# A change to a kernel

A Trainium2 kernel in raw Bass. Each change is traced through the code before it is run; then its result is given, and at the end why.

## The inputs

From the reference program:

~~~python
kernel_name = 'mk_decoder_preln_d1_seqx_r8_0a4958'
~~~

The reference program's inputs, by name, type and shape:

~~~text
x: float32 [8, 56, 128]
ctx_1024: float32 [8, 1500, 128]
mask_BxS2xS_ik0: int32 [8, 1500, 56]
L0_attn_W1q: float32 [128, 128]
L0_attn_b1q: float32 [128]
L0_attn_W2q: float32 [128, 128]
L0_attn_b2q: float32 [128]
L0_attn_W1k: float32 [128, 128]
L0_attn_b1k: float32 [128]
L0_attn_W2k: float32 [128, 128]
L0_attn_b2k: float32 [128]
L0_attn_W1v: float32 [128, 128]
L0_attn_b1v: float32 [128]
L0_attn_W2v: float32 [128, 128]
L0_attn_b2v: float32 [128]
L0_attn_ln_w: float32 [128]
L0_attn_ln_b: float32 [128]
L0_xattn_ln_w: float32 [128]
L0_xattn_ln_b: float32 [128]
L0_xattn_Wq: float32 [128, 512]
L0_xattn_Wkv: float32 [128, 1024]
L0_xattn_Wout: float32 [512, 128]
L0_ffn_gate_w: float32 [128, 8]
L0_ffn_w1: float32 [8, 128, 512]
L0_ffn_w3: float32 [8, 128, 512]
L0_ffn_w2: float32 [8, 512, 128]
~~~

## The kernel

This version passes the check below. Parts that the changes do not touch are left out, as marked.

~~~python
from contextlib import ExitStack
import numpy as np
import concourse.bass as bass
from concourse import mybir
ALU = mybir.AluOpType
ACT = mybir.ActivationFunctionType
AX = mybir.AxisListType
F32 = mybir.dt.float32
F16 = mybir.dt.float16
BF16 = mybir.dt.bfloat16
F32R = mybir.dt.float32r
I32 = mybir.dt.int32
U32 = mybir.dt.uint32
BATCH, SEQ, C = 8, 56, 128
NV = 1500
NB = 4
TB = BATCH * SEQ // NB
NT = BATCH * SEQ
H, DH = 8, 64
KS = 5
GT = 16
GB = TB // GT
G = NB * GB
GR = GT * KS
E, F = 8, 512
FC = F // 128
NCH = E * FC
WS = 6
EARLY = 6
FIRST_LATE = 10
PIECES = 8
PW = 3 * F // PIECES
NS = 4
NH = 6
LAG = 6
BEHIND = 3
U3 = 2
EPS = 1e-5
SCORE_SCALE = float((128.0 * 256.0) ** 0.5)
CG = 6
CHUNKS = [(a, min(a + CG, G)) for a in range(0, G, CG)]
QG = 4
QUADS = G // QG
HALVES = [(0, 2), (2, len(CHUNKS))]
def decoder_layer(nc, x, ctx_rows, mask, w_attn, cols, rows, w_x, w_gate, w_ffn, consts, out):
    with ExitStack() as stack:
        def sb(name, shape, dt=F32):
            return stack.enter_context(nc.sbuf_tensor(name, shape, dt))
        def sem(name):
            return stack.enter_context(nc.semaphore(name))
        bank = [stack.enter_context(nc.psum_tensor(f"bank{i}", [128, 512], F32)) for i in range(8)]
        col = sb("col", [128, 7])
        gate = sb("gate", [C, E])
        gate_hi = sb("gate_hi", [C, E], F32R)
        gate_lo = sb("gate_lo", [C, E], F32R)
        raw = sb("raw", [128, 2, 3 * F])
        cst = sb("cst", [128, 128 + TB + GT + NB + E])
        sel = sb("sel", [2 * E, E, 128], F32R)
        zeros = sb("zeros", [128, NT], BF16)
        unused = sb("unused", [128, 4])
        ident = cst[:, 0:128]
        causal = cst[0:TB, 128:128 + TB]
        own = cst[:, 128 + TB:128 + TB + GT]
        row_base = cst[0:TB, 128 + TB + GT:128 + TB + GT + NB]
        expert_no = cst[0:TB, 128 + TB + GT + NB:128 + TB + GT + NB + E]
        top = sb("top", [TB, NB, 8])
        top16 = sb("top16", [TB, NB, KS], F16)
        rep16 = sb("rep16", [TB, GB, H, GT], F16)
        row_idx = sb("row_idx", [TB, NB, KS], I32)
        keyrep = sb("keyrep", [128, GB, NB, KS])
        valid = sb("valid", [128, G, KS])
        vbias = sb("vbias", [128, G, KS])
        mhalf = sb("mhalf", [TB, NB])
        euler = sb("euler", [TB, NB])
        stats = sb("stats", [TB, NB, 6])
        mv = sb("mv", [TB, NB, 2])
        ve = sb("ve", [TB, NB])
        rstd = sb("rstd", [TB, NB])
        std = sb("std", [TB, NB])
        eps_of = sb("eps_of", [TB, 2])
        xn = sb("xn", [TB, NB, C])
        xnT = sb("xnT", [C, NT])
        on = sb("on", [TB, NB, C])
        xb = sb("xb", [TB, NB, C])
        x1 = sb("x1", [TB, NB, C])
        x2 = xb
        y_out = x1
        aw = sb("aw", [C, H, C])
        mw = sb("mw", [C, H, C])
# ... lines 90 to 115 left out
        with ExitStack() as later:
            sil, gated, hw = (later.enter_context(nc.sbuf_tensor(name, [128, NS, NT], F32))
                              for name in ("sil", "gated", "hw"))
            hh, hl = (later.enter_context(nc.sbuf_tensor(name, [128, NH, NT], F32R)) for name in ("hh", "hl"))
            wb = later.enter_context(nc.sbuf_tensor("wb", [128, 2, NT], F32))
# ... lines 121 to 130 left out
        with ExitStack() as early:
            def sb_early(name, shape, dt=F32):
                return early.enter_context(nc.sbuf_tensor(name, shape, dt))
# ... lines 134 to 137 left out
            hid = sb_early("hid", [C, 3, NT])
            x_tok = sb_early("x_tok", [TB, NB, C])
            row = sb_early("row", [TB, 3, C])
            qT = sb_early("qT", [C, NT])
# ... lines 142 to 146 left out
        x_in = sem("x_in")
        cst_in = sem("cst_in")
        wa_in = sem("wa_in")
        col_in = sem("col_in")
# ... lines 151 to 161 left out
        keyw_ready = sem("keyw_ready")
        small_ready = sem("small_ready")
        key_ready = sem("key_ready")
        top_ready = sem("top_ready")
        top16_ready = sem("top16_ready")
        idx_ready = sem("idx_ready")
# ... lines 168 to 174 left out
        var_ready = sem("var_ready")
        mv_ready = sem("mv_ready")
        std_ready = sem("std_ready")
        rstd_ready = sem("rstd_ready")
        xn_ready = sem("xn_ready")
        xnT_ps = sem("xnT_ps")
        xnT_ready = sem("xnT_ready")
# ... lines 182 to 234 left out
        BX = [bank[0], bank[1], bank[4], bank[5]]
        BG = [bank[6], bank[7], bank[6], bank[7], bank[6], bank[7], bank[7]]
        BS = [bank[0], bank[1], bank[4], bank[5], bank[2]]
        BA = [bank[3], bank[6]]
        BC = [bank[7], bank[0]]
        BO = [bank[1], bank[4], bank[5], bank[2]]
        BT = [bank[1], bank[3], bank[6], bank[5]]
        UP1 = [bank[0], bank[3], bank[6]]
        UP3 = [bank[7], bank[2], bank[5]]
        Y = bank[1]
        def spread_weights(eng, q):
            return eng.tensor_tensor(attx[:, q * QG:(q + 1) * QG, :, :],
                                     attn[:, q * QG:(q + 1) * QG, :].unsqueeze(3)
                                     .broadcast_to([128, QG, KS, GT]),
                                     own.unsqueeze(1).unsqueeze(1).broadcast_to([128, QG, KS, GT]), ALU.mult)
        FILL = 15
        EARLY_TOKENS = slice(0, (NB - 1) * TB)
        LATE_TOKENS = slice((NB - 1) * TB, NT)
        QUERIES_BY_DVE = [5, 7]
        SPREAD_BY_POOL = [1, 2, 5, 6]
        SPLIT_BY_ACT = [2, 3, 4, 5]
        CONTEXT_BY_ACT = [0, 1, 2, 5]
        def wait_context(eng, q):
            by_act = sum(p <= q for p in CONTEXT_BY_ACT)
            eng.wait_ge(cx_act, by_act)
            if q + 1 > by_act:
                eng.wait_ge(cx_dve, q + 1 - by_act)
        def context_by_head(copy, q):
            t0, t1 = q * QG * GT, (q + 1) * QG * GT
            return copy(cxT[:, :, t0:t1].rearrange("p h (g t) -> p g h t", t=GT),
                        BC[q % 2][:, :].rearrange("p (g h t) -> p g h t", h=H, t=GT))
        WHOLE = [(0, 3 * F)]
        HALVES_OF_WEIGHTS = [(0, 3 * F // 2), (3 * F // 2, 3 * F)]
        PARTS = [(p * PW, (p + 1) * PW) for p in range(PIECES)]
        def late_piece(i):
            n = i - FIRST_LATE
            return (EARLY + n // PIECES, n % PIECES) if 0 <= n < (E - EARLY) * PIECES else None
        def weights_beside(i):
            if i == FC:
                return 1
            return i // FC + 1 if i > FC and i % FC == FC - 1 and i // FC + 1 < E else 0
        def lo_count(e):
            return e + 1 + (e >= 4) if e < EARLY else EARLY + 1 + (e - EARLY + 1) * PIECES
        block = stack.enter_context(nc.Block())
        @block.sync
        def _(sp):
            sp.dma_start(x_tok[:, :, :], x.rearrange("(b p) c -> p b c", p=TB)).then_inc(x_in, 16)
            sp.dma_start(mask_sb[:, 0, :], mask[0]).then_inc(mask_in[0], 16)
            sp.dma_start(wa[:, :, :], w_attn).then_inc(wa_in, 16)
            sp.dma_start(mask_sb[:, 1, :], mask[1]).then_inc(mask_in[1], 16)
            sp.dma_start(wx[:, :, :, :], w_x).then_inc(wx_in, 16)
            for b in range(2, NB):
                sp.dma_start(mask_sb[:, b, :], mask[b]).then_inc(mask_in[b], 16)
            sp.dma_start(gate[:, :], w_gate).then_inc(gate_in, 16)
            for e in range(E):
                if e < 2:
                    sp.wait_ge(rows_in[e], 16 * KS)
                if e >= 2:
                    sp.wait_ge(wlo_ready, lo_count(e - 2))
                sp.dma_start(raw[:, e % 2, :], w_ffn[e]).then_inc(raw_in[e], 16)
            for n in range(2):
                sp.wait_ge(y_ready, n + 1)
                sp.dma_start(out.rearrange("(b p) c -> p b c", p=TB)[:, 2 * n:2 * n + 2, :],
                             y_out[:, 2 * n:2 * n + 2, :]).then_inc(y_stored, 16)
            sp.wait_ge(y_stored, 32)
        @block.gpsimd
        def _(pool):
            pool.memset(mhalf[:, :], -0.5)
            pool.memset(euler[:, :], float(np.e))
            pool.memset(eps_of[:, 0:1], EPS)
            pool.memset(eps_of[:, 1:2], EPS * EPS).then_inc(small_ready, 1)
            pool.iota(key_w[:, :], [[-1, NV]], base=NV, channel_multiplier=0,
                      allow_small_or_imprecise_dtypes=True).then_inc(keyw_ready, 1)
            def rsqrt(n, b0=0, b1=NB):
                if n == 0:
                    pool.wait_ge(small_ready, 1)
                pool.wait_ge(var_ready, n + 1)
                pool.tensor_tensor(rstd[:, b0:b1], ve[:, b0:b1], mhalf[:, b0:b1],
                                   ALU.pow).then_inc(rstd_ready, 1)
            rsqrt(0)
            pool.wait_ge(x_in, 16)
            pool.wait_ge(row_in, 16)
            pool.tensor_tensor(xb[:, :, :], x_tok[:, :, :], row[:, 2, :].unsqueeze(1).broadcast_to([TB, NB, C]),
                               ALU.add).then_inc(xb_ready, 1)
            pool.wait_ge(cst_in, 16)
            pool.tensor_tensor(sel[:, :, :], ident[0:2 * E, 0:E].unsqueeze(2).broadcast_to([2 * E, E, 128]),
                               ident[0:2 * E, E:2 * E].unsqueeze(2).broadcast_to([2 * E, E, 128]),
                               ALU.add).then_inc(sel_ready, 1)
            for j in range(NB * KS):
                b, k = j // KS, j % KS
                if k == 0:
                    pool.wait_ge(idx_ready, b + 1)
                pool.indirect_dma_start(
                    out=vt[:, b, k, :], out_offset=None, in_=ctx_rows,
                    in_offset=bass.IndirectOffsetOnAxis(ap=row_idx[:, b, k:k + 1], axis=0),
                ).then_inc(rows_in[b], 16)
            def split_low(e, p, a, z):
                if e in SPLIT_BY_ACT:
                    pool.wait_ge(whi_act, SPLIT_BY_ACT.index(e) + 1)
                else:
                    pool.wait_ge(whi_dve, e + 1 if e < EARLY else EARLY - len(SPLIT_BY_ACT) + (e - EARLY) * PIECES + p + 1)
                pool.tensor_tensor(wlo[:, e % WS, a:z], raw[:, e % 2, a:z],
                                   whi[:, e % WS, a:z].bitcast(F32), ALU.subtract).then_inc(wlo_ready, 1)
            split_low(0, 0, *WHOLE[0])
            for q in SPREAD_BY_POOL[0:2]:
                pool.wait_ge(attn_ready, 1)
                spread_weights(pool, q).then_inc(attx_pool, 1)
            split_low(1, 0, *WHOLE[0])
            for q in SPREAD_BY_POOL[2:4]:
                pool.wait_ge(attn_ready, 2)
                spread_weights(pool, q).then_inc(attx_pool, 1)
            split_low(2, 0, *WHOLE[0])
            rsqrt(1, 0, 1)
            split_low(3, 0, *WHOLE[0])
            rsqrt(2, 1, 2)
            rsqrt(3, 2, 3)
            split_low(4, 0, *HALVES_OF_WEIGHTS[0])
            rsqrt(4, 3, 4)
            split_low(4, 0, *HALVES_OF_WEIGHTS[1])
            pool.wait_ge(ld_ready, 1)
            pool.tensor_tensor(le[:, :], euler[:, :], ld[:, :], ALU.pow).then_inc(le_ready, 1)
            split_low(5, 0, *WHOLE[0])
            for i in range(NCH - 1):
                e = i // FC
                pool.wait_ge(wb_ready, e + 1)
                if i >= NS:
                    pool.wait_ge(hl_ready, i - NS + 1)
                pool.wait_ge(gated_ready, i + 1)
                pool.tensor_tensor(hw[:, i % NS, :], gated[:, i % NS, :], wb[:, e % 2, :],
                                   ALU.mult).then_inc(hw_ready, 1)
                if late_piece(i):
                    split_low(*late_piece(i), *PARTS[late_piece(i)[1]])
        @block.scalar
        def _(act):
            act.dma_start(cst[:, :], consts).then_inc(cst_in, 16)
            act.dma_start(col[:, :], cols).then_inc(col_in, 16)
            act.dma_start(row[:, :, :], rows.partition_broadcast(TB)).then_inc(row_in, 16)
            act.wait_ge(zeros_ready, 1)
            act.activation(unused[:, 0:1], zeros[:, 0:1], ACT.Gelu)
            act.wait_ge(cst_in, 16)
            act.copy(rep16[:, :, :, :], ident[0:TB, 0:TB].rearrange("p (i t) -> p i t", t=GT).unsqueeze(2)
                     .broadcast_to([TB, GB, H, GT])).then_inc(act_small, 1)
            act.wait_ge(col_in, 16)
            act.wait_ge(xnT_ps, 1)
            act.copy(xnT[:, :], bank[0][:, 0:NT]).then_inc(xnT_ready, 1)
            for n in range(3):
                act.wait_ge(h_ps, n + 1)
                act.activation(hid[:, n, :], bank[1 + n][:, 0:NT], ACT.Gelu,
                               bias=col[:, n:n + 1]).then_inc(hid_ready, 1)
            for n, dst in enumerate([qT, kT]):
                act.wait_ge(qkv_ps, n + 1)
                act.activation(dst[:, :], bank[4 + n][:, 0:NT], ACT.Identity,
                               bias=col[:, 3 + n:4 + n]).then_inc(qk_ready, 1)
            act.activation(unused[:, 2:3], zeros[:, 0:1], ACT.Sqrt)
            act.wait_ge(small_ready, 1)
            def head_weights(n):
                act.wait_ge(wh_ps, n + 1)
                act.mul((aw if n < 2 else mw)[:, n % 2:H:2, :],
                        bank[4 + n % 2][:, :].rearrange("p (j c) -> p j c", c=C),
                        DH ** -0.5 if n < 2 else 1.0).then_inc(wh_ready, 1)
            def deviation(n, scale):
                act.wait_ge(mv_ready, n + 1)
                act.activation(std[:, :], mv[:, :, 1], ACT.Sqrt, bias=eps_of[:, n:n + 1],
                               scale=scale).then_inc(std_ready, 1)
            head_weights(0)
            head_weights(1)
            deviation(0, 1.0)
            head_weights(2)
            head_weights(3)
            def rows_channels_first(b):
                for i, (k0, k1) in enumerate([(0, 4), (4, KS)]):
                    act.wait_ge(vgT_ps, 2 * b + i + 1)
                    act.copy(vgT[:, b * GB:(b + 1) * GB, k0:k1, :].rearrange("p g k t -> p k g t"),
                             bank[2 + i][:, 0:(k1 - k0) * TB].rearrange("p (k g t) -> p k g t", g=GB, t=GT)
                             ).then_inc(vgT_ready, 1)
            def rows_by_group(q):
                act.wait_ge(vg_ps, q + 1)
                act.copy(vg[:, q * QG:(q + 1) * QG, :].rearrange("p g c -> p (g c)"),
                         BG[q][0:GR, :]).then_inc(vg_ready, 1)
            rows_channels_first(0)
            rows_by_group(0)
            deviation(1, 1.0 + EPS)
            act.wait_ge(xnT_ps, 2)
            act.activation(xnT[:, :], bank[0][:, 0:NT], ACT.Identity, bias=col[:, 6:7],
                           scale=col[:, 5:6]).then_inc(xnT_ready, 1)
            rows_channels_first(1)
            for h in range(H):
                if h not in QUERIES_BY_DVE:
                    act.wait_ge(qp_ps, h + 1)
                    act.copy(qp[:, :, h, :], BX[h % 4][:, 0:NT].rearrange("p (g t) -> p g t", t=GT)
                             ).then_inc(qp_act, 1)
                if h in (1, 3):
                    rows_by_group((h + 1) // 2)
            rows_channels_first(2)
            act.activation(unused[:, 1:2], zeros[:, 0:1], ACT.Exp)
            rows_by_group(3)
            rows_channels_first(3)
            def exponentials(n):
                g0, g1 = CHUNKS[HALVES[n][0]][0], CHUNKS[HALVES[n][1] - 1][1]
                act.wait_ge(s3_ready, n + 1)
                act.activation(ex[:, g0:g1, :], s3[:, g0:g1, :], ACT.Exp).then_inc(ex_ready, 1)
            def weights_by_row(q):
                act.wait_ge(attT_ps, q + 1)
                act.copy(attT[:, q * QG:(q + 1) * QG, :].rearrange("p g r -> p (g r)"),
                         BA[q % 2][0:GR, :]).then_inc(attT_ready, 1)
            def context(q):
                act.wait_ge(cx_ps, q + 1)
                context_by_head(act.copy, q).then_inc(cx_act, 1)
            def split_high(e):
                act.wait_ge(raw_in[e], 16)
                act.copy(whi[:, e % WS, :], raw[:, e % 2, :]).then_inc(whi_act, 1)
            def tokens_high(b):
                act.wait_ge(xnT_ps, 3 + b)
                act.copy(xnh[:, b * TB:(b + 1) * TB], BT[b][:, 0:TB]).then_inc(xnh_ready, 1)
# ... lines 449 to 468 left out
            tokens_high(1)
            act.activation(unused[:, 3:4], zeros[:, 0:1], ACT.Silu)
            tokens_high(2)
            tokens_high(3)
            split_high(5)
            def weight_copy(e):
                act.wait_ge(wb_ps, e + 1)
                if e >= 2:
                    act.wait_ge(hw_ready, FC * (e - 1))
                act.copy(wb[:, e % 2, :], bank[4][:, 0:NT]).then_inc(wb_ready, 1)
            def silu(i):
                if i >= NS:
                    act.wait_ge(gated_ready, i - NS + 1)
                act.wait_ge(up_ps, 2 * i + 1)
                act.activation(sil[:, i % NS, :], UP1[i % 3][:, 0:NT], ACT.Silu).then_inc(sil_ready, 1)
            def hidden_high(i):
                if i >= NH:
                    act.wait_ge(down_done, i - NH + 1)
                if i < NCH - 1:
                    act.wait_ge(hw_ready, i + 1)
                else:
                    act.wait_ge(hw_last, 1)
                act.copy(hh[:, i % NH, :], hw[:, i % NS, :]).then_inc(hh_ready, 1)
# ... lines 492 to 505 left out
        def _(dve):
            chain = [0]
            def then(ins):
                chain[0] += 1
                ins.then_inc(dve_done, 1)
                dve.wait_ge(dve_done, chain[0])
            def mark_rows(b):
                if b == 0:
                    dve.wait_ge(keyw_ready, 1)
                dve.wait_ge(mask_in[b], 16)
                dve.scalar_tensor_tensor(out=key[:, b % 2, :], in0=mask_sb[:, b, :], scalar=0.0,
                                         in1=key_w[:, :], op0=ALU.not_equal,
                                         op1=ALU.mult).then_inc(key_ready, 1)
            def index_rows(b):
                dve.wait_ge(key_ready, b + 1)
                dve.max(top[:, b, :], key[:, b % 2, :]).then_inc(top_ready, 1)
                dve.wait_ge(top_ready, b + 1)
                dve.scalar_tensor_tensor(out=row_idx[:, b, :], in0=top[:, b, 0:KS], scalar=1.0,
                                         in1=row_base[:, b:b + 1].broadcast_to([TB, KS]), op0=ALU.max,
                                         op1=ALU.subtract, reverse1=True).then_inc(idx_ready, 1)
            def variance(src, b0=0, b1=NB, n=0):
                for b in range(b0, b1):
                    last = dve.bn_stats(stats[:, b, :], src[:, b, :])
                then(last)
                for b in range(b0, b1):
                    last = dve.bn_aggr(mv[:, b, :], stats[:, b, :])
                if n:
                    last.then_inc(mv_ready, 1)
                    dve.wait_ge(mv_ready, n)
                else:
                    then(last)
            def variance_eps(b0=0, b1=NB):
                dve.tensor_scalar(ve[:, b0:b1], mv[:, b0:b1, 1], EPS, None, ALU.add).then_inc(var_ready, 1)
            def normalise(dst, src, b0=0, b1=NB):
                for b in range(b0, b1):
                    last = dve.tensor_scalar(dst[:, b, :], src[:, b, :], mv[:, b, 0:1], rstd[:, b:b + 1],
                                             ALU.subtract, ALU.mult)
                return last
            def blocks(ap, n):
                return ap.unsqueeze(1).broadcast_to([ap.shape[0], n, ap.shape[1]])
            dve.memset(zeros[:, :], 0.0).then_inc(zeros_ready, 1)
            dve.wait_ge(x_in, 16)
            variance(x_tok)
            dve.wait_ge(cst_in, 16)
            variance_eps()
            dve.wait_ge(rstd_ready, 1)
            normalise(xn, x_tok).then_inc(xn_ready, 1)
            mark_rows(0)
            index_rows(0)
            mark_rows(1)
            index_rows(1)
            dve.wait_ge(row_in, 16)
            dve.wait_ge(qkv_ps, 3)
            dve.tensor_tensor(v_tok[:, :, :], bank[6][0:TB, :].rearrange("p (b c) -> p b c", b=NB),
                              blocks(row[:, 0, :], NB), ALU.add).then_inc(v_ready, 1)
            dve.wait_ge(s_ps, 1)
            dve.tensor_tensor(sT[:, :, :], bank[0][0:TB, 0:NB * TB].rearrange("p (b c) -> p b c", b=NB),
                              blocks(causal, NB), ALU.mult).then_inc(sT_ready, 1)
            mark_rows(2)
            dve.wait_ge(o_ps, 1)
            o_tok = bank[1][0:TB, :].rearrange("p (b c) -> p b c", b=NB)
            variance(o_tok, n=1)
            for b in range(NB):
                last = dve.scalar_tensor_tensor(out=on[:, b, :], in0=o_tok[:, b, :], scalar=mv[:, b, 0:1],
                                                in1=row[:, 1, :], op0=ALU.subtract, op1=ALU.mult)
            dve.wait_ge(std_ready, 1)
            then(dve.reciprocal(rstd[:, :], std[:, :]))
            dve.wait_ge(xb_ready, 1)
            for b in range(NB):
                last = dve.scalar_tensor_tensor(out=x1[:, b, :], in0=on[:, b, :], scalar=rstd[:, b:b + 1],
                                                in1=xb[:, b, :], op0=ALU.mult, op1=ALU.add)
            then(last)
            variance(x1, n=2)
            dve.wait_ge(std_ready, 2)
            then(dve.reciprocal(rstd[:, :], std[:, :]))
            normalise(xn, x1).then_inc(xn_ready, 1)
            index_rows(2)
            mark_rows(3)
            index_rows(3)
            dve.tensor_copy(top16[:, :, :], top[:, :, 0:KS]).then_inc(top16_ready, 1)
            def split_high(e, a, z):
                dve.wait_ge(raw_in[e], 16)
                if e >= WS:
                    dve.wait_ge(down_done, FC * (e - WS + 1))
                dve.tensor_copy(whi[:, e % WS, a:z], raw[:, e % 2, a:z]).then_inc(whi_dve, 1)
            dve.wait_ge(gate_in, 16)
            dve.tensor_copy(gate_hi[:, :], gate[:, :]).then_inc(gate_split, 1)
            dve.wait_ge(gate_split, 1)
            dve.tensor_tensor(gate_lo[:, :], gate[:, :], gate_hi[:, :].bitcast(F32),
                              ALU.subtract).then_inc(gate_split, 1)
            for h in QUERIES_BY_DVE:
                dve.wait_ge(qp_ps, h + 1)
                dve.tensor_copy(qp[:, :, h, :], BX[h % 4][:, 0:NT].rearrange("p (g t) -> p g t", t=GT)
                                ).then_inc(qp_dve, 1)
                if h == 5:
                    dve.wait_ge(keyrep_ps, 1)
                    dve.tensor_copy(keyrep[:, :, :, :].rearrange("p i b k -> p (i b k)"),
                                    bank[6][:, 0:GB * NB * KS]).then_inc(keyrep_read, 1)
                    dve.wait_ge(keyrep_read, 1)
                    then(dve.tensor_scalar(valid[:, :, :].rearrange("p (b i) k -> p b i k", b=NB),
                                           keyrep[:, :, :, :].rearrange("p i b k -> p b i k"), 1.0, None, ALU.min))
                    dve.tensor_scalar(vbias[:, :, :], valid[:, :, :], 10000.0, -10000.0, ALU.mult, ALU.add)
            split_high(0, *WHOLE[0])
            split_high(1, *WHOLE[0])
            def own_scores(c0, c1):
                for c in range(c0, c1 + 1):
                    if c < c1:
# ... lines 613 to 616 left out
                        dve.tensor_tensor(simx[:, c % 2, 0:z - a, :, :],
                                          BS[c][:, 0:(z - a) * GR].rearrange("p (g k t) -> p g k t", t=GT, k=KS),
                                          own.unsqueeze(1).unsqueeze(1).broadcast_to([128, z - a, KS, GT]),
                                          ALU.mult).then_inc(sim_read, 1)
                    if c > c0:
                        a, z = CHUNKS[c - 1]
# ... lines 623 to 626 left out
            def softmax(n):
                g0, g1 = CHUNKS[HALVES[n][0]][0], CHUNKS[HALVES[n][1] - 1][1]
                g = slice(g0, g1)
                def over_rows(ap):
                    return ap[:, g].unsqueeze(2).broadcast_to([128, g1 - g0, KS])
                then(dve.tensor_tensor(s1[:, g, :], sim[:, g, :], valid[:, g, :], ALU.mult))
                then(dve.tensor_tensor(s2[:, g, :], s1[:, g, :], vbias[:, g, :], ALU.add))
                then(dve.tensor_reduce(smax[:, g], s2[:, g, :], AX.X, ALU.max))
                dve.tensor_tensor(s3[:, g, :], s2[:, g, :], over_rows(smax), ALU.subtract
                                  ).then_inc(s3_ready, 1)
                dve.wait_ge(ex_ready, n + 1)
                then(dve.tensor_reduce(ssum[:, g], ex[:, g, :], AX.X, ALU.add))
                dve.reciprocal(srec[:, g], ssum[:, g])
                then(dve.tensor_tensor(exv[:, g, :], ex[:, g, :], valid[:, g, :], ALU.mult))
                dve.tensor_tensor(attn[:, g, :], exv[:, g, :], over_rows(srec), ALU.mult
                                  ).then_inc(attn_ready, 1)
                dve.wait_ge(attn_ready, n + 1)
                for q in range(g0 // QG, g1 // QG):
                    if q not in SPREAD_BY_POOL:
                        spread_weights(dve, q).then_inc(attx_dve, 1)
            for n, (c0, c1) in enumerate(HALVES):
                own_scores(c0, c1)
                softmax(n)
            def context(q):
                dve.wait_ge(cx_ps, q + 1)
                context_by_head(dve.tensor_copy, q).then_inc(cx_dve, 1)
            def add_context(b):
                dve.wait_ge(xo_ps, b + 1)
                then(dve.tensor_tensor(x2[:, b, :], x1[:, b, :], BO[b][0:TB, 0:C], ALU.add))
                variance(x2, b, b + 1)
                variance_eps(b, b + 1)
            def norm_context(b):
                dve.wait_ge(rstd_ready, 2 + b)
                normalise(xn, x2, b, b + 1).then_inc(xn_ready, 1)
            def tokens_low(b):
                t = slice(b * TB, (b + 1) * TB)
                dve.wait_ge(xnh_ready, b + 1)
                dve.tensor_tensor(xnl[:, t], BT[b][:, 0:TB], xnh[:, t].bitcast(F32),
                                  ALU.subtract).then_inc(xnl_ready, 1)
            context(3)
            add_context(0)
            context(4)
            norm_context(0)
            add_context(1)
            context(6)
            norm_context(1)
            tokens_low(0)
            add_context(2)
            norm_context(2)
            tokens_low(1)
            add_context(3)
            tokens_low(2)
            norm_context(3)
            tokens_low(3)
            def gate_hidden(i):
                if i >= NS:
                    dve.wait_ge(hw_ready, i - NS + 1)
                if i < U3:
                    dve.wait_ge(u3_ready, i + 1)
                else:
                    dve.wait_ge(up_ps, 2 * i + 2)
                dve.wait_ge(sil_ready, i + 1)
                dve.tensor_tensor(gated[:, i % NS, :], sil[:, i % NS, :],
                                  hw[:, i, :] if i < U3 else UP3[i % 3][:, 0:NT],
                                  ALU.mult).then_inc(gated_ready, 1)
            dve.wait_ge(logit_ps, NB)
            logits = bank[4][0:TB, 0:NB * E].rearrange("p (b e) -> p b e", b=NB)
            for b in range(NB):
                last = dve.max(ltop[:, b, :], logits[:, b, :])
            then(last)
            dve.tensor_tensor(ld[:, :], ltop[:, :, 1], ltop[:, :, 0], ALU.subtract).then_inc(ld_ready, 1)
            for b in range(NB):
                last = dve.max_index(lidx[:, b, :], ltop[:, b, :], logits[:, b, :])
            then(last)
            then(dve.tensor_copy(lidf[:, :, :], lidx[:, :, 0:2]))
            dve.tensor_tensor(pick[:, :, :, :],
                              expert_no.unsqueeze(1).unsqueeze(1).broadcast_to([TB, NB, 2, E]),
                              lidf[:, :, :].unsqueeze(3).broadcast_to([TB, NB, 2, E]), ALU.is_equal)
            dve.wait_ge(le_ready, 1)
            then(dve.tensor_scalar(lsum[:, :], le[:, :], 1.0, None, ALU.add))
            then(dve.reciprocal(lw[:, :, 0], lsum[:, :]))
            then(dve.tensor_tensor(lw[:, :, 1], le[:, :], lw[:, :, 0], ALU.mult))
            then(dve.tensor_tensor(pickw[:, :, :, :], pick[:, :, :, :],
                                   lw[:, :, :].unsqueeze(3).broadcast_to([TB, NB, 2, E]), ALU.mult))
            then(dve.tensor_tensor(wi[:, :, :], pickw[:, :, 0, :], pickw[:, :, 1, :], ALU.add))
            then(dve.tensor_copy(wparts[:, :, 0, :], wi[:, :, :]))
            dve.tensor_tensor(wparts[:, :, 1, :], wi[:, :, :], wparts[:, :, 0, :].bitcast(F32),
                              ALU.subtract).then_inc(wparts_ready, 1)
            dve.wait_ge(wT_ps, 1)
            dve.tensor_copy(wT[:, :], bank[4][0:2 * E, 0:NT]).then_inc(wT_ready, 1)
            gate_hidden(0)
            for i in range(1, BEHIND):
                gate_hidden(i)
            for i in range(BEHIND, NCH + BEHIND):
                if i < NCH:
                    gate_hidden(i)
                j = i - BEHIND
                dve.wait_ge(hh_ready, j + 1)
                dve.tensor_tensor(hl[:, j % NH, :], hw[:, j % NS, :], hh[:, j % NH, :].bitcast(F32),
                                  ALU.subtract).then_inc(hl_ready, 1)
                if i == NCH - 1:
                    dve.wait_ge(gated_ready, NCH)
                    dve.tensor_tensor(hw[:, i % NS, :], gated[:, i % NS, :], wb[:, (E - 1) % 2, :],
                                      ALU.mult).then_inc(hw_last, 1)
                if late_piece(i):
                    split_high(late_piece(i)[0], *PARTS[late_piece(i)[1]])
            dve.wait_ge(down_done, NCH)
            for n in range(2):
                t = slice(n * NT // 2, (n + 1) * NT // 2)
                dve.tensor_copy(yT[:, t], Y[:, t]).then_inc(yT_ready, 1)
            for n in range(2):
                b = slice(2 * n, 2 * n + 2)
                dve.wait_ge(y_ps, n + 1)
                dve.tensor_tensor(y_out[:, b, :], x2[:, b, :],
                                  bank[4 + n][0:TB, 0:2 * C].rearrange("p (b c) -> p b c", b=2),
                                  ALU.add).then_inc(y_ready, 1)
        @block.tensor
        def _(pe):
            def turn_tokens(n):
                pe.wait_ge(xn_ready, n + 1)
                for b in range(NB):
                    last = pe.transpose(bank[0][:, b * TB:(b + 1) * TB], xn[:, b, :], ident[0:TB, 0:TB])
                last.then_inc(xnT_ps, 1)
            def keep_warm(b, n):
                for _ in range(n):
                    pe.matmul(bank[b][:, 0:NT], zeros[:, 0:128], zeros[:, :], start=True, stop=True)
            pe.wait_ge(zeros_ready, 1)
            keep_warm(7, 17)
            pe.wait_ge(cst_in, 16)
            turn_tokens(0)
            pe.wait_ge(wa_in, 16)
            pe.wait_ge(xnT_ready, 1)
            for n in range(3):
                pe.matmul(bank[1 + n][:, 0:NT], wa[:, n, :], xnT[:, :], start=True, stop=True).then_inc(h_ps, 1)
            for n in range(2):
                pe.wait_ge(hid_ready, n + 1)
                pe.matmul(bank[4 + n][:, 0:NT], wa[:, 3 + n, :], hid[:, n, :],
                          start=True, stop=True).then_inc(qkv_ps, 1)
            pe.wait_ge(hid_ready, 3)
            for b in range(NB):
                last = pe.matmul(bank[6][0:TB, b * C:(b + 1) * C], hid[:, 2, b * TB:(b + 1) * TB],
                                 wa[:, 5, :], start=True, stop=True)
            last.then_inc(qkv_ps, 1)
            pe.wait_ge(qk_ready, 2)
            for b in range(NB):
                t = slice(b * TB, (b + 1) * TB)
                last = pe.matmul(bank[0][0:TB, t], kT[:, t], qT[:, t], start=True, stop=True)
            last.then_inc(s_ps, 1)
            pe.wait_ge(wx_in, 16)
            def head_weights(n):
                if n >= 2:
                    pe.wait_ge(wh_ready, n - 1)
                p = slice(DH * (n % 2), DH * (n % 2) + DH)
                for j in range(4):
                    last = pe.matmul(bank[4 + n % 2][:, j * C:(j + 1) * C],
                                     wx[p, 2 * (n // 2), j, :], wx[p, 2 * (n // 2) + 1, j, :],
                                     start=True, stop=True)
                last.then_inc(wh_ps, 1)
# ... lines 785 to 793 left out
            def rows_channels_first(b):
                pe.wait_ge(rows_in[b], 16 * KS)
                for i, (k0, k1) in enumerate([(0, 4), (4, KS)]):
                    if b >= 1:
                        pe.wait_ge(vgT_ready, 2 * (b - 1) + i + 1)
                    for k in range(k0, k1):
                        last = pe.transpose(bank[2 + i][:, (k - k0) * TB:(k - k0 + 1) * TB], vt[:, b, k, :],
                                            ident[0:TB, 0:TB])
                    last.then_inc(vgT_ps, 1)
            def rows_by_group(q):
                pe.wait_ge(vgT_ready, 2 * (((q + 1) * QG - 1) // GB + 1))
                if q == QUADS - 1:
                    wait_context(pe, 2)
                elif q >= 2:
                    pe.wait_ge(vg_ready, q - 1)
                for j in range(QG):
                    last = pe.transpose(BG[q][0:GR, j * C:(j + 1) * C],
                                        vgT[:, q * QG + j, :, :].rearrange("p k t -> p (k t)"), ident)
                last.then_inc(vg_ps, 1)
# ... lines 813 to 850 left out
            def weights_by_row(q):
                if q in SPREAD_BY_POOL:
                    pe.wait_ge(attx_pool, SPREAD_BY_POOL.index(q) + 1)
                else:
                    pe.wait_ge(attx_dve, q + 1 - sum(p < q for p in SPREAD_BY_POOL))
                if q >= 2:
                    pe.wait_ge(attT_ready, q - 1)
                for j in range(QG):
                    last = pe.transpose(BA[q % 2][0:GR, j * 128:(j + 1) * 128],
                                        attx[:, q * QG + j, :, :].rearrange("p k t -> p (k t)"), ident)
                last.then_inc(attT_ps, 1)
            def context(q):
                pe.wait_ge(attT_ready, q + 1)
                if q >= 2:
                    wait_context(pe, q - 2)
                for j in range(QG):
                    g = q * QG + j
                    last = pe.matmul(BC[q % 2][:, j * 128:(j + 1) * 128], vg[:, g, :], attT[:, g, :],
                                     start=True, stop=True)
                last.then_inc(cx_ps, 1)
            def output(b):
                wait_context(pe, ((b + 1) * GB - 1) // QG)
                for h in range(H):
                    last = pe.matmul(BO[b][0:TB, 0:C], cxT[:, h, b * TB:(b + 1) * TB],
                                     mw[:, h, :], start=(h == 0), stop=(h == H - 1))
                last.then_inc(xo_ps, 1)
            def turn_block(b):
                pe.wait_ge(xn_ready, 3 + b)
                pe.transpose(BT[b][:, 0:TB], xn[:, b, :], ident[0:TB, 0:TB]).then_inc(xnT_ps, 1)
            def logits(b):
                pe.wait_ge(gate_split, 2)
                pe.wait_ge(xnl_ready, b + 1)
                t = slice(b * TB, (b + 1) * TB)
                part = bank[4][0:TB, b * E:(b + 1) * E]
                pe.matmul(part, xnh[:, t], gate_hi[:, :], start=True, stop=False)
                pe.matmul(part, xnh[:, t], gate_lo[:, :], start=False, stop=False)
                pe.matmul(part, xnl[:, t], gate_hi[:, :], start=False, stop=True).then_inc(logit_ps, 1)
            def product_high(out, part, e, c, high, start):
                w = slice(part * F + c * 128, part * F + (c + 1) * 128)
                pe.matmul(out, whi[:, e % WS, w], high, start=start, stop=False, skip_group_check=True)
                pe.matmul(out, wlo[:, e % WS, w], high, start=False, stop=False, skip_group_check=True)
            def product_low(out, part, e, c, low, stop):
                w = slice(part * F + c * 128, part * F + (c + 1) * 128)
                return pe.matmul(out, whi[:, e % WS, w], low, start=False, stop=stop, skip_group_check=True)
            def product(out, part, e, c, high, low, start, stop):
                product_high(out, part, e, c, high, start)
                return product_low(out, part, e, c, low, stop)
            def up_w1(i, t=slice(0, NT)):
                if i % FC == 0:
                    pe.wait_ge(wlo_ready, lo_count(i // FC))
                if i >= 3:
                    pe.wait_ge(sil_ready, i - 2)
                last = product(UP1[i % 3][:, t], 0, i // FC, i % FC, xnh[:, t], xnl[:, t], True, True)
                if t.stop == NT:
                    last.then_inc(up_ps, 1)
            def up_w3(i, t=slice(0, NT)):
                if 3 <= i < 3 + U3:
                    pe.wait_ge(u3_ready, i - 2)
                elif i >= 3:
                    pe.wait_ge(gated_ready, i - 2)
                last = product(UP3[i % 3][:, t], 1, i // FC, i % FC, xnh[:, t], xnl[:, t], True, True)
                if t.stop == NT:
                    last.then_inc(up_ps, 1)
# ... lines 914 to 955 left out
            def down(i):
                pe.wait_ge(hl_ready, i + 1)
                product(Y[:, 0:NT], 2, i // FC, i % FC, hh[:, i % NH, :], hl[:, i % NH, :],
                        i == 0, i == NCH - 1).then_inc(down_done, 1)
            def weights_of(e):
                if e >= 1:
                    pe.wait_ge(wb_ready, e)
                pe.matmul(bank[4][:, 0:NT], sel[:, e, :], wT[:, :], start=True, stop=True).then_inc(wb_ps, 1)
# ... lines 964 to 990 left out
def kernel(x, ctx_1024, mask_BxS2xS_ik0, L0_attn_W1q, L0_attn_b1q, L0_attn_W2q, L0_attn_b2q, L0_attn_W1k,
# ... lines 992 to 997 left out
    INNER = H * DH
    def by_heads(w):
        return a(w).reshape(H // 2, 2 * DH, C).transpose(1, 0, 2)
    wkv = a(L0_xattn_Wkv)
    consts = np.zeros((128, 128 + TB + GT + NB + E), np.float32)
    consts[:, 0:128] = np.eye(128)
    j, i = np.arange(TB)[:, None], np.arange(TB)[None, :]
# ... lines 1005 to 1028 left out
    args = [nc.dram_tensor(name, v.shape, mybir.dt.from_np(v.dtype), kind="ExternalInput").ap()
            for name, v in arrays.items()]
    out = nc.dram_tensor("out", (NT, C), F32, kind="ExternalOutput").ap()
    decoder_layer(nc, *args, out)
    r = run_bass_kernel_spmd(nc, [arrays], core_ids=[0])
    return r.results[0]["out"].reshape(BATCH, SEQ, C)
~~~

## The check

Each version is built for the chip and then run in the instruction-level simulator with its race detector on. The run must end, and the outputs must be finite and agree with the reference within bounds. A version can fail by a data race, a semaphore race, a deadlock, NaN or inf, wrong values, a read of memory that it has not written, or a refusal by the build. The simulator fills memory that was never written with NaN and refuses most reads of bytes that still belong to an earlier tile.

## Change 1, to the kernel above

~~~diff
--- before.py
+++ after.py
@@ -57,7 +57,7 @@
         cst = sb("cst", [128, 128 + TB + GT + NB + E])
         sel = sb("sel", [2 * E, E, 128], F32R)
         zeros = sb("zeros", [128, NT], BF16)
-        unused = sb("unused", [128, 4])
+        unused = sb("unused", [128, 5])
         ident = cst[:, 0:128]
         causal = cst[0:TB, 128:128 + TB]
         own = cst[:, 128 + TB:128 + TB + GT]
@@ -306,12 +306,9 @@
             pool.iota(key_w[:, :], [[-1, NV]], base=NV, channel_multiplier=0,
                       allow_small_or_imprecise_dtypes=True).then_inc(keyw_ready, 1)
             def rsqrt(n, b0=0, b1=NB):
-                if n == 0:
-                    pool.wait_ge(small_ready, 1)
                 pool.wait_ge(var_ready, n + 1)
                 pool.tensor_tensor(rstd[:, b0:b1], ve[:, b0:b1], mhalf[:, b0:b1],
                                    ALU.pow).then_inc(rstd_ready, 1)
-            rsqrt(0)
             pool.wait_ge(x_in, 16)
             pool.wait_ge(row_in, 16)
             pool.tensor_tensor(xb[:, :, :], x_tok[:, :, :], row[:, 2, :].unsqueeze(1).broadcast_to([TB, NB, C]),
@@ -344,12 +341,13 @@
                 pool.wait_ge(attn_ready, 2)
                 spread_weights(pool, q).then_inc(attx_pool, 1)
             split_low(2, 0, *WHOLE[0])
-            rsqrt(1, 0, 1)
+            pool.wait_ge(small_ready, 1)
+            rsqrt(0, 0, 1)
             split_low(3, 0, *WHOLE[0])
-            rsqrt(2, 1, 2)
-            rsqrt(3, 2, 3)
+            rsqrt(1, 1, 2)
+            rsqrt(2, 2, 3)
             split_low(4, 0, *HALVES_OF_WEIGHTS[0])
-            rsqrt(4, 3, 4)
+            rsqrt(3, 3, 4)
             split_low(4, 0, *HALVES_OF_WEIGHTS[1])
             pool.wait_ge(ld_ready, 1)
             pool.tensor_tensor(le[:, :], euler[:, :], ld[:, :], ALU.pow).then_inc(le_ready, 1)
@@ -369,7 +367,14 @@
             act.dma_start(cst[:, :], consts).then_inc(cst_in, 16)
             act.dma_start(col[:, :], cols).then_inc(col_in, 16)
             act.dma_start(row[:, :, :], rows.partition_broadcast(TB)).then_inc(row_in, 16)
+            def deviation(n, eps, scale):
+                act.wait_ge(mv_ready, n)
+                act.activation(std[:, :], mv[:, :, 1], ACT.Sqrt, bias=eps_of[:, eps:eps + 1],
+                               scale=scale).then_inc(std_ready, 1)
             act.wait_ge(zeros_ready, 1)
+            act.activation(unused[:, 4:5], zeros[:, 0:1], ACT.Sqrt)
+            act.wait_ge(small_ready, 1)
+            deviation(1, 0, 1.0)
             act.activation(unused[:, 0:1], zeros[:, 0:1], ACT.Gelu)
             act.wait_ge(cst_in, 16)
             act.copy(rep16[:, :, :, :], ident[0:TB, 0:TB].rearrange("p (i t) -> p i t", t=GT).unsqueeze(2)
@@ -386,19 +391,14 @@
                 act.activation(dst[:, :], bank[4 + n][:, 0:NT], ACT.Identity,
                                bias=col[:, 3 + n:4 + n]).then_inc(qk_ready, 1)
             act.activation(unused[:, 2:3], zeros[:, 0:1], ACT.Sqrt)
-            act.wait_ge(small_ready, 1)
             def head_weights(n):
                 act.wait_ge(wh_ps, n + 1)
                 act.mul((aw if n < 2 else mw)[:, n % 2:H:2, :],
                         bank[4 + n % 2][:, :].rearrange("p (j c) -> p j c", c=C),
                         DH ** -0.5 if n < 2 else 1.0).then_inc(wh_ready, 1)
-            def deviation(n, scale):
-                act.wait_ge(mv_ready, n + 1)
-                act.activation(std[:, :], mv[:, :, 1], ACT.Sqrt, bias=eps_of[:, n:n + 1],
-                               scale=scale).then_inc(std_ready, 1)
             head_weights(0)
             head_weights(1)
-            deviation(0, 1.0)
+            deviation(2, 0, 1.0)
             head_weights(2)
             head_weights(3)
             def rows_channels_first(b):
@@ -413,7 +413,7 @@
                          BG[q][0:GR, :]).then_inc(vg_ready, 1)
             rows_channels_first(0)
             rows_by_group(0)
-            deviation(1, 1.0 + EPS)
+            deviation(3, 1, 1.0 + EPS)
             act.wait_ge(xnT_ps, 2)
             act.activation(xnT[:, :], bank[0][:, 0:NT], ACT.Identity, bias=col[:, 6:7],
                            scale=col[:, 5:6]).then_inc(xnT_ready, 1)
@@ -534,22 +534,22 @@
                     dve.wait_ge(mv_ready, n)
                 else:
                     then(last)
+            def inverse(n):
+                dve.wait_ge(std_ready, n)
+                then(dve.reciprocal(rstd[:, :], std[:, :]))
             def variance_eps(b0=0, b1=NB):
                 dve.tensor_scalar(ve[:, b0:b1], mv[:, b0:b1, 1], EPS, None, ALU.add).then_inc(var_ready, 1)
             def normalise(dst, src, b0=0, b1=NB):
                 for b in range(b0, b1):
-                    last = dve.tensor_scalar(dst[:, b, :], src[:, b, :], mv[:, b, 0:1], rstd[:, b:b + 1],
-                                             ALU.subtract, ALU.mult)
-                return last
+                    dve.tensor_scalar(dst[:, b, :], src[:, b, :], mv[:, b, 0:1], rstd[:, b:b + 1],
+                                      ALU.subtract, ALU.mult).then_inc(xn_ready, 1)
             def blocks(ap, n):
                 return ap.unsqueeze(1).broadcast_to([ap.shape[0], n, ap.shape[1]])
             dve.memset(zeros[:, :], 0.0).then_inc(zeros_ready, 1)
             dve.wait_ge(x_in, 16)
-            variance(x_tok)
-            dve.wait_ge(cst_in, 16)
-            variance_eps()
-            dve.wait_ge(rstd_ready, 1)
-            normalise(xn, x_tok).then_inc(xn_ready, 1)
+            variance(x_tok, n=1)
+            inverse(1)
+            normalise(xn, x_tok)
             mark_rows(0)
             index_rows(0)
             mark_rows(1)
@@ -564,21 +564,19 @@
             mark_rows(2)
             dve.wait_ge(o_ps, 1)
             o_tok = bank[1][0:TB, :].rearrange("p (b c) -> p b c", b=NB)
-            variance(o_tok, n=1)
+            variance(o_tok, n=2)
             for b in range(NB):
                 last = dve.scalar_tensor_tensor(out=on[:, b, :], in0=o_tok[:, b, :], scalar=mv[:, b, 0:1],
                                                 in1=row[:, 1, :], op0=ALU.subtract, op1=ALU.mult)
-            dve.wait_ge(std_ready, 1)
-            then(dve.reciprocal(rstd[:, :], std[:, :]))
+            inverse(2)
             dve.wait_ge(xb_ready, 1)
             for b in range(NB):
                 last = dve.scalar_tensor_tensor(out=x1[:, b, :], in0=on[:, b, :], scalar=rstd[:, b:b + 1],
                                                 in1=xb[:, b, :], op0=ALU.mult, op1=ALU.add)
             then(last)
-            variance(x1, n=2)
-            dve.wait_ge(std_ready, 2)
-            then(dve.reciprocal(rstd[:, :], std[:, :]))
-            normalise(xn, x1).then_inc(xn_ready, 1)
+            variance(x1, n=3)
+            inverse(3)
+            normalise(xn, x1)
             index_rows(2)
             mark_rows(3)
             index_rows(3)
@@ -656,8 +654,8 @@
                 variance(x2, b, b + 1)
                 variance_eps(b, b + 1)
             def norm_context(b):
-                dve.wait_ge(rstd_ready, 2 + b)
-                normalise(xn, x2, b, b + 1).then_inc(xn_ready, 1)
+                dve.wait_ge(rstd_ready, 1 + b)
+                normalise(xn, x2, b, b + 1)
             def tokens_low(b):
                 t = slice(b * TB, (b + 1) * TB)
                 dve.wait_ge(xnh_ready, b + 1)
@@ -743,8 +741,8 @@
         @block.tensor
         def _(pe):
             def turn_tokens(n):
-                pe.wait_ge(xn_ready, n + 1)
                 for b in range(NB):
+                    pe.wait_ge(xn_ready, n * NB + b + 1)
                     last = pe.transpose(bank[0][:, b * TB:(b + 1) * TB], xn[:, b, :], ident[0:TB, 0:TB])
                 last.then_inc(xnT_ps, 1)
             def keep_warm(b, n):
@@ -875,7 +873,7 @@
                                      mw[:, h, :], start=(h == 0), stop=(h == H - 1))
                 last.then_inc(xo_ps, 1)
             def turn_block(b):
-                pe.wait_ge(xn_ready, 3 + b)
+                pe.wait_ge(xn_ready, 2 * NB + b + 1)
                 pe.transpose(BT[b][:, 0:TB], xn[:, b, :], ident[0:TB, 0:TB]).then_inc(xnT_ps, 1)
             def logits(b):
                 pe.wait_ge(gate_split, 2)
~~~

### Trace

1. Diff in order.
 - `unused` grows from [128, 4] to [128, 5].
 - Pool: the full-width `rsqrt(0)` goes, and the `small_ready` wait moves to before `rsqrt(0, 0, 1)`. The four late calls are renumbered 0 to 3 and touch `rstd`, `ve`, `mhalf`, `var_ready`, `rstd_ready`.
 - Scalar: `deviation(n, eps, scale)` is defined earlier, with a new Sqrt on `unused[:, 4:5]`. A new `deviation(1, 0, 1.0)` comes before Gelu, and the later calls become n = 2 and 3. These touch `mv`, `eps_of`, `std`, `mv_ready`, `std_ready`.
 - Vector: `inverse(n)` is new and `normalise` increments `xn_ready` once per block. The first norm becomes `variance(x_tok, n=1); inverse(1); normalise(xn, x_tok)`. `dve.wait_ge(cst_in, 16)`, the first `variance_eps()` and the wait on `rstd_ready` 1 are removed.
 - Vector: later `variance` numbers become 2 and 3, and `norm_context` waits for `1 + b`.
 - Tensor: `turn_tokens` waits for `n * NB + b + 1`, and `turn_block` for `2 * NB + b + 1`.

2. `unused[:, 4:5]`: does column 4 exist, and is the input written? Five columns exist, and `act.wait_ge(zeros_ready, 1)` stands directly before the activation. Growth is 4 bytes per partition. Closed.

3. Counts of `mv_ready` and `std_ready`. `variance(x_tok, n=1)` increments `mv_ready` to 1 on the last `bn_aggr`, then waits for it. `deviation(1, ...)` waits for 1 and raises `std_ready` to 1, and `inverse(1)` waits for that. For `o_tok` the values are 2, 2, 2; for `x1` they are 3, 3, 3. The later `variance(x2, b, b + 1)` uses n=0 and goes through `then`. The order on Scalar is 1, 2, 3 and on Vector the same, so each wait has one source. Closed by the matching arguments.

4. Does the early `deviation` read unwritten bytes? `eps_of[:, 0:1]` and `[:, 1:2]` are written by Pool memsets, the last with `small_ready`. Scalar waits for `small_ready` 1 before deviation 1. Eps column 0 gives sqrt(var + 1e-5) for norms 1 and 2, and column 1 with scale 1 + EPS stays for norm 3. `mv` was completed under `mv_ready`. Values agree with the intended normalisation.

5. Can `std`, `rstd` or `mv` be overwritten too soon? `deviation(2)` writes `std` after `mv_ready` 2, which Vector raises only after `then(dve.reciprocal(...))` of inverse 1 has completed. `inverse(2)` writes `rstd` after the `normalise(xn, x_tok)` instructions, with `then` calls and waits on later Vector instructions between them. `bn_aggr` of `o_tok` rewrites `mv` after `inverse(1)` waited for `std_ready` 1, so Scalar's read had ended. The reciprocal's result reaches `normalise` through `then`, which waits for `dve_done`. No stale `[P,1]` scalar arises.

6. Is there a new cycle at the start? Scalar waits for `zeros_ready` (Vector memset), `small_ready` (Pool memset, with no wait before it), and `mv_ready` 1 (Vector, after `x_in`). Vector then waits for `std_ready` 1. Its DMAs `cst`, `col` and `row` are issued before any Scalar wait. Pool no longer needs `var_ready` before `xb`. Nothing circles.

7. Late `rsqrt`. `var_ready` is now raised only by `variance_eps(b, b + 1)` in `add_context(b)`, to 1..4. `rsqrt(0, 0, 1)` waits for 1, `rsqrt(1, 1, 2)` for 2, `rsqrt(3, 3, 4)` for 4. `rstd_ready` becomes 1..4, and `norm_context(0)` waits for 1, `norm_context(3)` for 4. The read of `mhalf` on Pool is preceded by `pool.wait_ge(small_ready, 1)`. Pool's `rstd` write follows a `var_ready` raised after the completed `then` calls of Vector, past the last `rstd` read for `x1`. Consistent.

8. `xn_ready`. The first `normalise` raises 1..4, and `turn_tokens(0)` waits for 1, 2, 3, 4. The second raises 5..8, and n=1 waits for 5..8. `norm_context(b)` raises 9..12, and `turn_block(b)` waits for 9+b: 9, 10, 11, 12. The old values were 1, 2, 3..6. Each transpose reads `xn[:, b, :]`, the block its count covers. The call of `turn_tokens(1)` is in left-out lines; its definition is printed. Counts close.

9. Removed `dve.wait_ge(cst_in, 16)`: what on Vector depended on it? `row_base = cst[0:TB, 128 + TB + GT:...]`, `causal`, `own` and `expert_no` are all views of `cst`, which `act.dma_start(cst[:, :], consts).then_inc(cst_in, 16)` writes. Vector's remaining waits must supply the order.

10. First such reader: `index_rows(0)`, whose `scalar_tensor_tensor` has `in1=row_base[:, b:b + 1].broadcast_to([TB, KS])`. Vector's waits up to there:
 - `x_in` 16 (Sync DMA of `x_tok`).
 - `dve_done` 1, from its own statistics.
 - `mv_ready` 1, its own.
 - `std_ready` 1, from Scalar.
 - `dve_done` 2, from the reciprocal.
 - `keyw_ready` 1, from Pool.
 - `mask_in[0]` 16, from another DMA.
 - `key_ready` 1 and `top_ready` 1, its own.
 None is `cst_in`.

11. Does any of these carry `cst_in` indirectly? `std_ready` 1 comes from `deviation(1, 0, 1.0)`, which stands before Scalar's `act.wait_ge(cst_in, 16)`. Scalar has only issued the DMA by then; issue is not completion, and the Trainium skill's DMA page on queues and completion order gives the full semaphore increment as what shows the data has landed. `keyw_ready` is raised by the iota, before Pool's `pool.wait_ge(cst_in, 16)`. `mask_in[0]` and `x_in` belong to DMAs issued from Sync, and that page states no order between separate DMAs. The old path through `rstd_ready` is gone, and the direct wait too. So the DMA write of `cst` columns 256..259 and Vector's read of column 256 have no order.

12. Do the next readers stand the same way? `index_rows(1)` reads column 257 with only `mask_in[1]` added, so it is unordered too. `causal` comes after `dve.wait_ge(s_ps, 1)`, which descends from Tensor's `pe.wait_ge(cst_in, 16)`, so that read and later `own` and `expert_no` reads are ordered. The fault is confined to the first two `index_rows` calls.

13. Would the values suffer? `cst` is 268 fp32 columns, about 137 KB, and issued first on Scalar, while `mask_in[0]` and the chain of norm and key work come after. In a usual schedule the bytes land long before, so neither NaN nor wrong rows is expected. A detector that checks ordering does not depend on this luck. The gather through `row_idx` would be the later victim if they did not land.

14. Weighing: counts, values and deadlock close. The one fault is the unordered read of `row_base` in `index_rows(0)` against the `consts` DMA, present on every schedule because no wait links them. The forecast is a data race on `cst` as the first failure.

Verdict before the run: it fails with a data race (chance of passing: 5 in 100).

### Result

The version failed with a data race.

~~~text
RaceCondition: Single-core race (core 0)
READ(cst) without proper synchronization with prior op WRITE(cst) that updates cst_in to 16, but this READ only waited on cst_in >= 0. The prior op is SDMA packets on HWDGE queue of Activation (qActDynamicHW) engines 0,1,2,3,4,5,6,7,8,9,10,11,12,13,14,15 (#0 on engine 0).
Prior Instruction I-344 : ACT DMACopy out=[dt.float32@cst_set:[[268, 128], [1, 268]]] in=[dt.float32@consts_set:[[268, 128], [1, 268]]] queue=qActDynamicHW mode=Copy oob_is_err=True cce_op=AluOpType.bypass single_packet=False ant_dge_precooked=True  update:S[cst_in]+=16
Current Instruction I-704 : DVE TensorScalarPtr wait:S[top_ready]>=1 out=[dt.int32@row_idx_set:[[20, 112], [1, 5]]] in=[dt.float32@top_set:[[32, 112], [1, 5]], 1, dt.float32@cst_set+256:[[268, 112], [0, 5]]] op0=AluOpType.max reverse0=False op1=AluOpType.subtract reverse1=True apply_transpose=False is_tensor_scalar_addr=False is_scalar_tensor_tensor=True is_tensor_tensor_scan=False negate_second_output=False  update:S[idx_ready]++1
~~~

## Trying a fix

Step 10 found it: I-704 is `index_rows(0)`, reading `cst` from column 256 (128 + 112 + 16, `row_base`); prior write is I-344. `cst_in >= 0` shows the missing wait. A wait before `index_rows(0)` also covers `index_rows(1)` and keeps the first normalisation free of it.

~~~diff
--- before.py
+++ after.py
@@ -552,4 +552,5 @@
             normalise(xn, x_tok)
             mark_rows(0)
+            dve.wait_ge(cst_in, 16)
             index_rows(0)
             mark_rows(1)
~~~

The wait stands before Vector's first read of `cst`, so both early `row_base` reads follow the whole DMA. No count changes, and the DMA is issued on Scalar before any wait, so no cycle arises. Steps 3, 7 and 8 hold the renumbered counts together. What remains is a second race hidden by the first, perhaps in left-out lines that use `xn_ready` or `cst`, or a numeric shift from Sqrt in the first norm; both look unlikely. Chance of passing: 93 in 100.

The patched version passed the check.

The run confirms the cause: the patched version passed, though it was not run on a chip. The patch cures the fault and keeps the change. It holds back `dve.max(top[:, b, :], key[:, b % 2, :])` too, which reads no `cst`, but leaves the first norm and `mark_rows(0)` free. `index_rows(1)` follows the same wait, and no other printed place needs mending. The forecast's risk in left-out lines was a guess; the pass shows no second fault.

## Why change 1 failed

The Trainium skill's DMA page gives the rule: a DMA's data has landed once the full completion count has arrived; issue, or another DMA's completion, does not by itself show it. Before the change Vector's own `dve.wait_ge(cst_in, 16)`, ahead of `variance_eps()`, protected both early `row_base` reads.

The printed waits give a chip no other order either. Late constants could give wrong `row_idx` values and wrong gathered rows; how often was not measured.

The trace in hindsight. The forecast was right, and by the real cause. Steps 9 to 11 decided it: the removed wait, the first reader of `row_base`, and the list of semaphores that do not carry `cst_in`.

Step 12 is false in "with only `mask_in[1]` added": `index_rows(1)` also adds `key_ready` 2 and `top_ready` 2. Both are Vector's own, so its conclusion stands.

Step 11 is too broad in "that page states no order between separate DMAs": by that page a semaphore increment lands after every earlier write from the same DMA engine. Nothing here makes the `consts` writes earlier than those of the DMAs that Sync issues, so its conclusion stands. In step 6, "Its DMAs" are Scalar's, not Vector's.

Step 13's "In a usual schedule the bytes land long before" is a guess about timing, not run. Step 8's counts rest in part on the call of `turn_tokens(1)`, which is left out.

The patched version differs from the failing one only by the wait, so its pass shows, in the simulator, no deadlock and no early read from the renumbered counts.

To carry over. When a change removes a wait on a DMA's semaphore along with the work beside it, list every later access to any view of that buffer that the wait ordered, on the same engine or on an engine that waits for it, and check that each is still ordered after the DMA's completion, for example by a remaining wait that descends from its full completion count, not merely after an engine that has issued the DMA.
